# A change to a kernel

A Trainium2 kernel in raw Bass. Each change is traced through the code before it is run; then its result is given, and at the end why.

## The inputs

From the reference program:

~~~python
kernel_name = 'mk_flamingo_gated_d2_seqx_r8_0cca89'
~~~

The reference program's inputs, by name, type and shape:

~~~text
x: float32 [2, 512, 128]
ctx_1024: float32 [2, 32, 128]
mask_Bx1xSxS2_bk1: bool [2, 1, 512, 32]
g_xattn: float32 [2]
g_ffn: float32 [2]
L0_xattn_Wq: float32 [128, 128]
L0_xattn_bq: float32 [128]
L0_xattn_Wk: float32 [128, 128]
L0_xattn_bk: float32 [128]
L0_xattn_Wv: float32 [128, 128]
L0_xattn_bv: float32 [128]
L0_xattn_Wo: float32 [128, 128]
L0_xattn_bo: float32 [128]
L0_ffn_gamma1: float32 [128]
L0_ffn_Wq: float32 [128, 128]
L0_ffn_bq: float32 [128]
L0_ffn_Wdown: float32 [128, 64]
L0_ffn_bdown: float32 [64]
L0_ffn_Wup: float32 [64, 256]
L0_ffn_bup: float32 [256]
L0_ffn_Wo: float32 [128, 128]
L0_ffn_bo: float32 [128]
L0_ffn_gamma2: float32 [128]
L0_ffn_Wg: float32 [128, 8]
L0_ffn_bg: float32 [8]
L0_ffn_We: float32 [8, 128, 128]
L1_xattn_Wq: float32 [128, 128]
L1_xattn_bq: float32 [128]
L1_xattn_Wk: float32 [128, 128]
L1_xattn_bk: float32 [128]
L1_xattn_Wv: float32 [128, 128]
L1_xattn_bv: float32 [128]
L1_xattn_Wo: float32 [128, 128]
L1_xattn_bo: float32 [128]
L1_ffn_Wr: float32 [128, 64]
L1_ffn_br: float32 [64]
L1_ffn_Wup: float32 [64, 128, 32]
L1_ffn_bup: float32 [64, 32]
L1_ffn_Wgate: float32 [64, 128, 32]
L1_ffn_bgate: float32 [64, 32]
L1_ffn_Wdown: float32 [64, 32, 128]
L1_ffn_bdown: float32 [64, 128]
~~~

## The kernel

This version passes the check below. Parts that the changes do not touch are left out, as marked.

~~~python
from contextlib import ExitStack
import concourse.bass as bass
from concourse import mybir
ALU = mybir.AluOpType
ACT = mybir.ActivationFunctionType
AX = mybir.AxisListType
F32 = mybir.dt.float32
F32R = mybir.dt.float32r
U8 = mybir.dt.uint8
def at_least(eng, sem, value):
    if value > 0:
        eng.wait_ge(sem, value)
class Steps:
    def __init__(self, eng, sem):
        self.eng, self.sem, self.n = eng, sem, 0
    def mark(self, ins):
        ins.then_inc(self.sem, 1)
        self.n += 1
        return self.n
    def wait(self, n=None):
        self.eng.wait_ge(self.sem, self.n if n is None else n)
def gated_layers(nc, a, out):
    B, S, D = a["x"].shape
    C = a["ctx_1024"].shape[1]
    HD = 8
    H = D // HD
    T = B * S
    P = 128
    NT = T // P
    TB = S // P
    L = a["L0_ffn_Wdown"].shape[1]
    E0 = a["L0_ffn_We"].shape[0]
    E1, _, EH = a["L1_ffn_Wup"].shape
    G = 64
    NG = T // G
    BUDGET = NG * 16
    NC = E1 * EH // P
    EC = P // EH
    CH = P // C
    HC = H // CH
    HC9 = HD + 1
    SC = float(HD) ** -0.5
    HALF = T // 2
    GH = HALF // G
    assert P == D and B == 2 and HALF == S == 512 and 2 * E1 == P and H * C == 512
    with ExitStack() as ctx:
        def sb(name, shape, dt=F32):
            return ctx.enter_context(nc.sbuf_tensor(name, shape, dt))
        def bank(name):
            return ctx.enter_context(nc.psum_tensor(name, [P, 512], F32))
        def sem(name):
            return ctx.enter_context(nc.semaphore(name))
        x = sb("x_tok", [P, NT, D])
        ctx_in = sb("ctx_in", [B * C, D])
        bcol = sb("bcol", [P, 4])
        gcol = sb("gcol", [P, 4])
        tg = sb("tg", [P, 4])
        brow = sb("brow", [P, 8 * D + E0 + E1])
        maskt = sb("maskt", [P, NT, C], U8)
        fq_in = sb("fq_in", [P, D])
        fdown_in = sb("fdown_in", [P, L])
        fup_in = sb("fup_in", [L, 2 * D])
        bup_row = sb("bup_row", [1, 2 * D])
        bdown_col = sb("bdown_col", [L, 1])
        gam = sb("gam", [P, 2])
        fo = sb("fo", [P, D])
        wg = sb("wg", [P, E0])
        we = sb("we", [P, E0, D])
        wr = sb("wr", [P, E1])
        wup = sb("wup", [P, E1, EH])
        wgate = sb("wgate", [P, E1, EH])
        wdn = sb("wdn", [P, NC, D])
        bdn = sb("bdn", [P, 2, D])
        bug_in = sb("bug_in", [2 * NC, P])
        bug = sb("bug", [P, 2, NC])
        ident = sb("ident", [P, P])
        row0 = sb("row0", [P, P])
        headmask = sb("headmask", [P, H])
        jmask = sb("jmask", [P, CH])
        eps = sb("eps", [P, 3])
        neg = sb("neg", [P, 1])
        ones = sb("ones", [P, 512])
        swap = sb("swap", [P, P])
        samehalf = sb("samehalf", [P, P])
        low2high = sb("low2high", [P, P])
        upto = sb("upto", [P, P])
        high = sb("high", [P, 1])
        sel = sb("sel", [P, 2, NC, P], F32R)
        halfcol = sb("halfcol", [P, 2])
        sel_mark = sb("sel_mark", [P, 2])
        def before(name, shape, dt=F32):
            with nc.sbuf_tensor(name, shape, dt) as tensor:
                return tensor
        products = before("products", [P, 2, 2, H * H * HD])
        ws = before("ws", [P, NC, 2, 2, P], F32R)
        hg_high = sb("hg_high", [P, NC // 2, T])
        assert 2 * 2 * H * H * HD == NC * 2 * 2 * P == NC // 2 * T
        hg_low = sb("hg_low", [P, NC // 2, T])
        early = hg_low[:, :, :].rearrange("p c t -> p (c t)")
        def hidden_values(c, b):
            return (hg_low, hg_high)[c // (NC // 2)][:, c % (NC // 2), b * HALF:(b + 1) * HALF]
        taken = [0]
        def shared(*dims):
            n = 1
            for d in dims:
                n *= d
            part = early[:, taken[0]:taken[0] + n]
            taken[0] += n
            assert taken[0] <= NC // 2 * T
            names = "abc"[:len(dims)]
            return part.rearrange(f"p ({' '.join(names)}) -> p {' '.join(names)}", **dict(zip(names, dims)))
# ... lines 112 to 119 left out
        wqkv = sb("wqkv", [P, 3 * D])
        bqs = sb("bqs", [P, 2])
        st6 = sb("st6", [P, TB, 6])
        mv = sb("mv", [P, 4 * NT, 2])
        lnv = sb("lnv", [P, 4 * NT])
        rstd = sb("rstd", [P, 4 * NT])
        lnu = sb("lnu", [P, NT])
        ustd = sb("ustd", [P, NT])
        negm, nmr, nmu = [sb(n, [P, NT]) for n in ("negm", "nmr", "nmu")]
        y = sb("y", [P, 2, D])
        yB = shared(NT, D)
        yT = sb("yT", [P, 2, P])
        yTD = sb("yTD", [P, T])
        qT = sb("qT", [P, 2, P])
        mx = sb("mx", [P, 2, H])
        e = shared(2, 512)
        eT = shared(2, 512)
        den = sb("den", [P, 2, H])
        rec = sb("rec", [P, 2, H])
        o = sb("o", [P, 2, D])
        oT = sb("oT", [P, 2, D])
        qkv = shared(4, 3 * D)
        prod, prov = products[:, 0], products[:, 1]
        sB = sb("sB", [P, 2, H * H])
        eB = sb("eB", [P, 2, H * H])
# ... lines 145 to 150 left out
        h2 = sb("h2", [P, 2, D])
        h2T = sb("h2T", [P, P])
        gmx = sb("gmx", [P, NT])
        gex = sb("gex", [P, 2, E0])
        gsum = sb("gsum", [P, NT])
        grec = sb("grec", [P, NT])
        rmx = sb("rmx", [P, NT])
        rex = sb("rex", [P, 2, E1])
        rsum = sb("rsum", [P, NT])
        rrec = sb("rrec", [P, NT])
        rsc = sb("rsc", [P, TB, 2, E1])
        rT = sb("rT", [P, HALF])
        sort = [sb(f"sort{i}", [P, HALF]) for i in (0, 1)]
        gs = sb("gs", [P, GH])
        gmin = sb("gmin", [P, GH])
        xh = before("xh", [P, T], F32R)
        allgs = sb("allgs", [P, 2 * HALF])
        xl = before("xl", [P, T], F32R)
        junk = sb("junk", [P, 2, 2 * HALF], mybir.dt.bfloat16)
        small = sb("small", [P, 16, GH])
        lmax = sb("lmax", [1, 4])
        st2 = sb("st2", [P, 8])
        gt = sb("gt", [P, HALF])
        other = gt
        cum = sb("cum", [P, HALF])
# ... lines 176 to 180 left out
        larger = gsb[:, :, :].rearrange("p a t -> p (a t)").bitcast(mybir.dt.bfloat16).rearrange("p (k t) -> p k t", k=3)
        fsr = sb("fsr", [P, 2, HALF], F32R)
        hgate = allgs[:, :].rearrange("p (e d) -> p e d", e=E0)
        hgateT = gsb[:, 0:2, :].rearrange("p a t -> p (a t)")
        rden = sb("rden", [P, 2, TB])
        scale3 = sb("scale3", [P, 2, TB])
        fT = sb("fT", [P, T])
        diag = fT[:, :].rearrange("p (c q) -> p c q", c=GH)
        res = allgs[:, :].rearrange("p (t d) -> p t d", t=NT)
        pTA, pTB, pS0, pS1, pE0, pE1, pO, pW = [bank(n) for n in ("pTA", "pTB", "pS0", "pS1", "pE0", "pE1", "pO", "pW")]
        pS, pE = (pS0, pS1), (pE0, pE1)
        BC = (pS0, pS1, pTA, pTB)
        ld_x = [sem("ld_x0"), sem("ld_x1")]
        ld_ctx = sem("ld_ctx")
        ld_w = [[sem(f"ld_w{l}k"), sem(f"ld_w{l}qvo")] for l in (0, 1)]
        ld_gate = sem("ld_gate")
        ld_b = [sem("ld_b0"), sem("ld_b1")]
        ld_rows = [sem(f"ld_rows{k}") for k in range(3)]
        ld_mask = sem("ld_mask")
        ld_ffn0 = sem("ld_ffn0")
        ld_ffn1 = sem("ld_ffn1")
        ld_up = sem("ld_up")
        ld_bug = sem("ld_bug")
        stored = sem("stored")
        rows_zero = sem("rows_zero")
# ... lines 206 to 282 left out
        hg_pool = sem("hg_pool")
        rT_low = sem("rT_low")
        compared = sem("compared")
        counted = sem("counted")
        mask_done = sem("mask_done")
        fs_whole = sem("fs_whole")
        pick_vec = sem("pick_vec")
        pick_ps = sem("pick_ps")
        allgs_done = sem("allgs_done")
        fs_done = sem("fs_done")
        bc_ps = sem("bc_ps")
        h_done = sem("h_done")
        down_ps = sem("down_ps")
        fT_done = sem("fT_done")
        res_ps = sem("res_ps")
        res_done = sem("res_done")
        BO0, BOF, BO1, BV0, BV1, BQKV = (i * D for i in range(6))
        BG = BQKV + 3 * D
        BR = BG + E0
        SCHEDULE = []
        for stage, first, last, beside in (("A", -4, NT + 1, 0), ("B", -4, NT + 2, 6), ("C", -4, NT + 1, 6), ("D", -3, NT, 6)):
            new = [(stage, i) for i in range(first, last + 1)]
            pairs = 4 if stage == "C" else beside
            old, SCHEDULE = SCHEDULE[len(SCHEDULE) - beside:], SCHEDULE[:len(SCHEDULE) - beside]
            SCHEDULE += [step for pair in zip(old, new[:pairs]) for step in pair] + old[pairs:] + new[pairs:]
        PIECES = 8
        def piece(k):
            which, first, n = k // (PIECES // 2), k % (PIECES // 2) * (2 * NC // PIECES), 2 * NC // PIECES
            src = (wup, wgate)[which][:, first * EC:(first + n) * EC, :].rearrange("p (c j) h -> p c (j h)", c=n)
            return src, ws[:, first:first + n, which, 0, :], ws[:, first:first + n, which, 1, :]
        PARTS = 6
        def ahead(l, t):
            return l == 1 and 0 <= t < 2
        HP = 12
        UNITS = [(c, b) for c in range(NC) for b in range(2)]
        COUNTED = (0, 1, 2, 3, 4)
        COUNTS = [(c, c in COUNTED) for c in (0, 1, 5, 2, 6, 3, 4, 7)]
        SORT = []
        k = 2
        while k <= HALF:
            SORT.append((k, None))
            j = k // 4
            while j >= 1:
                SORT.append((k, j))
                j //= 2
            k *= 2
        MERGE = [(HALF, HALF // 2), (HALF, HALF // 4), (HALF, HALF // 8)]
# ... lines 330 to 332 left out
        def _(sp):
            def col(name):
                return a[name].rearrange("(n a) -> n a", a=1)
            def row(name):
                return a[name].rearrange("(a n) -> a n", a=1)
            def attention_weight(l, i):
                sp.dma_start(w_in[l][:, i, :], a[f"L{l}_xattn_" + ("Wq", "Wk", "Wv", "Wo")[i]]).then_inc(
                    ld_w[l][int(i != 1)], 16)
            xr = a["x"].rearrange("b (t p) d -> p (b t) d", p=P)
            sp.dma_start(ctx_in[:, :], a["ctx_1024"].rearrange("b s d -> (b s) d")).then_inc(ld_ctx, 16)
            for i in (1, 0):
                attention_weight(0, i)
            sp.dma_start(x[:, 0:TB, :], xr[:, 0:TB, :]).then_inc(ld_x[0], 16)
            attention_weight(0, 2)
            attention_weight(0, 3)
            sp.dma_start(x[:, TB:NT, :], xr[:, TB:NT, :]).then_inc(ld_x[1], 16)
            for i in (1, 2, 0, 3):
                attention_weight(1, i)
            sp.dma_start(bcol[:, 2:3], col("L1_xattn_bq")).then_inc(ld_b[1], 16)
            sp.dma_start(bcol[:, 3:4], col("L1_xattn_bk")).then_inc(ld_b[1], 16)
            sp.wait_ge(rows_zero, 1)
            sp.dma_start(brow[0:1, BV1:BV1 + D], row("L1_xattn_bv")).then_inc(ld_rows[1], 16)
            sp.dma_start(fdown_in[:, :], a["L0_ffn_Wdown"]).then_inc(ld_ffn0, 16)
            sp.dma_start(fup_in[:, :], a["L0_ffn_Wup"]).then_inc(ld_ffn0, 16)
            sp.dma_start(bup_row[:, :], row("L0_ffn_bup")).then_inc(ld_ffn0, 16)
            sp.dma_start(bdown_col[:, :], col("L0_ffn_bdown")).then_inc(ld_ffn0, 16)
            for i in range(2):
                sp.dma_start(gam[:, i:i + 1], col(f"L0_ffn_gamma{i + 1}")).then_inc(ld_ffn0, 16)
            sp.dma_start(fq_in[:, :], a["L0_ffn_Wq"]).then_inc(ld_ffn0, 16)
            sp.dma_start(fo[:, :], a["L0_ffn_Wo"]).then_inc(ld_ffn0, 16)
            sp.dma_start(wg[:, :], a["L0_ffn_Wg"]).then_inc(ld_ffn0, 16)
            sp.dma_start(we[:, :, :], a["L0_ffn_We"].rearrange("e d f -> d e f")).then_inc(ld_ffn0, 16)
            for i, w in enumerate(("bup", "bgate")):
                sp.dma_start(bug_in[i * NC:(i + 1) * NC, :],
                             a["L1_ffn_" + w].rearrange("(c j) h -> c (j h)", j=EC)).then_inc(ld_bug, 16)
            for name, at, n in (("L0_ffn_bq", BQKV, D), ("L0_ffn_bo", BOF, D), ("L0_ffn_bg", BG, E0),
                                ("L1_xattn_bo", BO1, D), ("L1_ffn_br", BR, E1)):
                sp.dma_start(brow[0:1, at:at + n], row(name)).then_inc(ld_rows[2], 16)
            mr = a["mask_Bx1xSxS2_bk1"].rearrange("b o (t p) c -> p (b o t) c", p=P)
            sp.dma_start(maskt[:, :, :], mr).then_inc(ld_mask, 16)
            sp.dma_start(wr[:, :], a["L1_ffn_Wr"]).then_inc(ld_ffn1, 16)
            sp.dma_start(wup[:, :, :], a["L1_ffn_Wup"].rearrange("e d h -> d e h")).then_inc(ld_up, 16)
            sp.dma_start(wgate[:, :, :], a["L1_ffn_Wgate"].rearrange("e d h -> d e h")).then_inc(ld_up, 16)
            sp.dma_start(wdn[:, :, :], a["L1_ffn_Wdown"].rearrange("(c j) h d -> (j h) c d", j=EC)).then_inc(ld_up, 16)
            sp.wait_ge(bdn_zero, 2)
            for b in range(2):
                sp.dma_start(bdn[b * E1:(b + 1) * E1, b, :], a["L1_ffn_bdown"]).then_inc(ld_up, 16)
            orr = out.rearrange("b (t p) d -> p (b t) d", p=P)
            for b in range(2):
                sp.wait_ge(res_done, TB * (b + 1))
                sp.dma_start(orr[:, b * TB:(b + 1) * TB, :], res[:, b * TB:(b + 1) * TB, :]).then_inc(stored, 16)
            sp.wait_ge(stored, 32)
        @block.gpsimd
        def _(pool):
            steps = Steps(pool, pool_steps)
            def mask_from(tile, value, *selects):
                steps.mark(nc.gpsimd.memset(tile, value))
                for op, fill, base, pattern, mult in selects:
                    steps.wait()
                    steps.mark(nc.gpsimd.affine_select(out=tile, in_=tile, compare_op=op, fill=fill, base=base,
                                                       pattern=pattern, channel_multiplier=mult))
# ... lines 394 to 403 left out
            def block_keys(l):
                pool.wait_ge(kT_done[l], 1)
                for b in range(B):
                    nc.gpsimd.tensor_tensor(
                        kblk[l][:, b, :, :],
                        kT[l][:, b * C:(b + 1) * C].unsqueeze(1).to_broadcast([P, H, C]),
                        headmask[:, :].unsqueeze(2).to_broadcast([P, H, C]), ALU.mult).then_inc(kblk_done, 1)
# ... lines 411 to 430 left out
            def mul_qk(t):
                pool.wait_ge(qkv_done, t + 1)
                at_least(pool, redqk, t - 1)
                q = qkv[:, t % 4, 0:D].rearrange("p (h d) -> p h d", h=H)
                k = qkv[:, t % 4, D:2 * D].rearrange("p (h d) -> p h d", h=H)
                nc.gpsimd.tensor_tensor(prod[:, t % 2, :].rearrange("p (h g d) -> p h g d", h=H, g=H),
                                        q.unsqueeze(2).to_broadcast([P, H, H, HD]),
                                        k.unsqueeze(1).to_broadcast([P, H, H, HD]), ALU.mult).then_inc(mulqk, 1)
            def mul_av(t):
                pool.wait_ge(eB_done, t + 1)
                at_least(pool, redav, t - 1)
                w = eB[:, t % 2, :].rearrange("p (h g) -> p h g", h=H)
                v = qkv[:, t % 4, 2 * D:3 * D].rearrange("p (d g) -> p d g", d=HD)
                nc.gpsimd.tensor_tensor(prov[:, t % 2, :].rearrange("p (h d g) -> p h d g", h=H, d=HD)[:, 0:HP],
                                        w[:, 0:HP].unsqueeze(2).to_broadcast([P, HP, HD, H]),
                                        v.unsqueeze(1).to_broadcast([P, HP, HD, H]), ALU.mult).then_inc(mulav, 1)
            def weight_low(k):
                pool.wait_ge(w_high, k + 1)
                src, high, low = piece(k)
                nc.gpsimd.tensor_tensor(low, src, high.bitcast(F32), ALU.subtract).then_inc(w_low, 1)
            def normalise_c(t):
                n = 2 * NT + t
                pool.wait_ge(rstd_done, n + 1)
                pool.wait_ge(yT_ps, n - 1)
                nc.gpsimd.tensor_scalar(y[:, n % 2, :], x[:, t, :], mv[:, n, 0:1], rstd[:, n:n + 1],
                                        ALU.subtract, ALU.mult).then_inc(yC_done, 1)
            for t in range(NT + 1):
                if t < NT:
# ... lines 459 to 469 left out
            for t in range(NT):
                pool.wait_ge(x_high, t + 1)
                pool.wait_ge(yT_done, 3 * NT + t + 1)
                cols = slice(t * P, (t + 1) * P)
                nc.gpsimd.tensor_tensor(xl[:, cols], yTD[:, cols], xh[:, cols].bitcast(F32), ALU.subtract).then_inc(x_low, 1)
            pool.wait_ge(rT_done, 2)
            nc.gpsimd.tensor_tensor(fsr[:, 1, :], rT[:, :], fsr[:, 0, :].bitcast(F32), ALU.subtract).then_inc(rT_low, 1)
            for u, (c, b) in enumerate(UNITS):
                pool.wait_ge(gsb_done, u + 1)
                if u == 0:
                    pool.wait_ge(rT_ps, 1)
                nc.gpsimd.tensor_tensor(hidden_values(c, b), gsb[:, u % 3, :], silu[:, u % 4, :],
                                        ALU.mult).then_inc(hg_pool, 1)
            pool.wait_ge(hg_pool, len(UNITS))
            for b in range(2):
                at_least(pool, sel_done, b)
                mask_from(sel_f32.rearrange("p (c j h) -> p c j h", c=NC, j=EC), 0.0,
                          (ALU.not_equal, 1.0, -b * E1, [[-EC, NC], [-1, EC], [0, EH]], 1))
                steps.wait()
                nc.gpsimd.memset(sel_mark[:, b:b + 1], 0.0).then_inc(sel_made, 1)
            pool.wait_ge(mask_done, 1)
            nc.gpsimd.tensor_tensor(fs[:, :], gt[:, :], rT[:, :], ALU.mult).then_inc(fs_whole, 1)
        @block.scalar
        def _(act):
            steps = Steps(act, act_steps)
            def col(name):
                return a[name].rearrange("(n a) -> n a", a=1)
            for i, g in enumerate(("g_xattn", "g_ffn")):
                act.dma_start(gcol[:, 2 * i:2 * i + 2], a[g].partition_broadcast(P)).then_inc(ld_gate, 16)
            act.dma_start(bcol[:, 1:2], col("L0_xattn_bk")).then_inc(ld_b[0], 16)
            act.dma_start(bcol[:, 0:1], col("L0_xattn_bq")).then_inc(ld_b[0], 16)
            act.wait_ge(rows_zero, 1)
            for name, at in (("L0_xattn_bv", BV0), ("L0_xattn_bo", BO0)):
                act.dma_start(brow[0:1, at:at + D], a[name].rearrange("(a n) -> a n", a=1)).then_inc(ld_rows[0], 16)
            nc.scalar.preload_act_table_set("exp_and_others")
            act.wait_ge(ld_gate, 32)
            nc.scalar.activation(tg[:, :], gcol[:, :], ACT.Tanh).then_inc(tg_done, 1)
            nc.scalar.preload_act_table_set("natural_log_exp_and_others")
            def setup0():
                act.wait_ge(setup_ps, 3)
                nc.scalar.activation(wT[0][:, 0, :], pE[0][:, 0:D], ACT.Copy).then_inc(wT_done, 1)
                nc.scalar.activation(wT[0][:, 2:4, :].rearrange("p i n -> p (i n)"), pE[0][:, D:3 * D],
                                     ACT.Copy).then_inc(wT_done, 1)
                act.wait_ge(ld_b[0], 32)
                steps.mark(nc.scalar.mul(bqs[:, 0:1], bcol[:, 0:1], SC))
                steps.wait()
            def weights_ready(k):
                if k in (0, 1, 2, 4):
                    act.wait_ge(part_ps, k + 1)
                if k == 0:
                    nc.scalar.activation(wT[1][:, 0:3, :].rearrange("p i n -> p (i n)"), pTB[:, P:P + 3 * D],
                                         ACT.Copy).then_inc(part_read, 1)
                elif k == 1:
                    steps.mark(nc.scalar.activation(wT[1][:, 3, :], pTB[:, P:2 * P], ACT.Copy))
                    nc.scalar.activation(bug[:, :, :].rearrange("p i c -> p (i c)"), pTB[:, 2 * P:2 * P + 2 * NC],
                                         ACT.Copy).then_inc(part_read, 1)
                    act.wait_ge(ld_b[1], 32)
                    steps.mark(nc.scalar.mul(bqs[:, 1:2], bcol[:, 2:3], SC))
                elif k == 2:
                    nc.scalar.activation(kT[1][:, :], pTB[:, P:P + B * C], ACT.Identity, bias=bcol[:, 3:4]).then_inc(kT_done[1], 1)
                    nc.scalar.activation(wdT[:, :], pTB[0:L, 2 * P:2 * P + D], ACT.Copy).then_inc(part_read, 1)
                elif k == 4:
                    kv = pTB[:, P:P + 2 * D].rearrange("p (g k d) -> p k g d", g=H, k=2)
# ... lines 533 to 568 left out
            def copy_oT(n):
                act.wait_ge(oT_ps, n + 1)
                at_least(act, w_ps, n - 1)
                nc.scalar.activation(oT[:, n % 2, :], pTB[:, 0:P], ACT.Copy).then_inc(oT_done, 1)
            def exponentials(k):
                act.wait_ge(e_shift, k + 1)
                nc.scalar.activation(e[:, k % 2, :], e[:, k % 2, :], ACT.Exp).then_inc(e_done, 1)
# ... lines 576 to 606 left out
            def normalise(t):
                act.wait_ge(rstd_done, NT + t + 1)
                k = steps.mark(nc.scalar.activation(nmu[:, t:t + 1], ustd[:, t:t + 1], ACT.Copy, scale=negm[:, t:t + 1]))
                steps.wait(std_step[t])
                steps.mark(nc.scalar.activation(nmr[:, t:t + 1], rstd[:, NT + t:NT + t + 1], ACT.Copy, scale=negm[:, t:t + 1]))
                steps.wait(k)
                at_least(act, yT_ps, NT + t - 1)
                nc.scalar.activation(y[:, t % 2, :], x[:, t, :], ACT.Identity, bias=nmu[:, t:t + 1],
                                     scale=ustd[:, t:t + 1]).then_inc(yB_ready, 1)
                steps.wait(k + 1)
                nc.scalar.activation(yB[:, t, :], x[:, t, :], ACT.Identity, bias=nmr[:, t:t + 1],
                                     scale=rstd[:, NT + t:NT + t + 1]).then_inc(yB_done, 1)
            def heads(i):
# ... lines 620 to 634 left out
                if 0 <= t < NT:
# ... lines 636 to 642 left out
                    at_least(act, h2T_ps, t - 1)
                    nc.scalar.activation(h2[:, t % 2, :], xp[:, t % 2, :], ACT.Copy, scale=rms[:, t:t + 1]).then_inc(h2_done, 1)
                if 0 <= t < NT:
                    act.wait_ge(h2T_ps, t + 1)
                    at_least(act, gl_ps, t)
                    nc.scalar.activation(h2T[:, :], pTB[:, P:2 * P], ACT.Copy).then_inc(h2T_done, 1)
                if 0 <= i + 2 < NT:
                    act.wait_ge(proj_ps, NT + i + 2 + 1)
                    at_least(act, mulav, i - 1)
                    at_least(act, mulav_vec, i - 1)
                    nc.scalar.activation(qkv[:, (i + 2) % 4, :], pS[i % 2][:, 0:3 * D], ACT.Copy).then_inc(qkv_done, 1)
                if 0 <= i + 4 < NT:
                    normalise(i + 4)
# ... lines 656 to 669 left out
            def router(i):
                if 0 <= i + 2 < NT:
                    copy_yT(3 * NT + i + 2)
                if 0 <= i < NT:
                    act.wait_ge(rmx_done, i + 1)
                    at_least(act, rsc_done, i - 1)
                    nc.scalar.activation(rex[:, i % 2, :], pS[i % 2][:, 0:E1], ACT.Exp, bias=rmx[:, i:i + 1],
                                         accum_out=rsum[:, i:i + 1]).then_inc(rex_done, 1)
# ... lines 678 to 689 left out
            act.wait_ge(rT_ps, 1)
            nc.scalar.activation(rT[:, :], pTB[:, :], ACT.Copy).then_inc(rT_done, 1)
            nc.scalar.activation(fsr[:, 0, :], pTB[:, :], ACT.Copy).then_inc(rT_done, 1)
            for u, (c, b) in enumerate(UNITS):
                act.wait_ge(up_ps, u + 1)
                if u >= 4:
                    act.wait_ge(hg_pool, u - 3)
                nc.scalar.activation(silu[:, u % 4, :], pS[b][:, :], ACT.Silu, bias=bug[:, 0, c:c + 1]).then_inc(silu_done, 1)
                act.wait_ge(gate_ps, u + 1)
                at_least(act, hg_pool, u - 2)
                nc.scalar.activation(gsb[:, u % 3, :], pE[b][:, :], ACT.Identity, bias=bug[:, 1, c:c + 1]).then_inc(gsb_done, 1)
            act.wait_ge(pick_ps, 1)
            for b in range(2):
                nc.scalar.activation(allgs[:, b * HALF:(b + 1) * HALF], (pTA, pTB)[b][:, :], ACT.Copy).then_inc(allgs_done, 1)
            for k, c in enumerate(COUNTED):
                act.wait_ge(compared, k + 1)
                at_least(act, counted, k)
                nc.scalar.activation(junk[:, 1, :], larger[:, k % 3, :], ACT.Copy,
                                     accum_out=small[:, 0, c:c + 1]).then_inc(counted, 1)
            for b in range(2):
                act.wait_ge(sel_made, b + 1)
                nc.scalar.activation(sel[:, b, :, :].rearrange("p c q -> p (c q)"), sel_f32, ACT.Copy).then_inc(sel_done, 1)
            for b in range(2):
                act.wait_ge(down_ps, b + 1)
                nc.scalar.activation(fT[:, b * HALF:(b + 1) * HALF], pE[b][:, :], ACT.Copy).then_inc(fT_done, 1)
        @block.tensor
        def _(pe):
            mm = nc.tensor.matmul
            transpose = nc.tensor.transpose
            def bias(dst, row):
                return mm(dst, row0[:, :], row, start=False, stop=True)
            def values(l, b, dst):
                mm(dst, ctx4[:, b, :, :].rearrange("p j k -> p (j k)"), wT[l][:, 2, :], start=True, stop=False)
                at = (BV0, BV1)[l]
                return bias(dst, brow[:, at:at + D])
            pe.wait_ge(consts, 1)
            pe.wait_ge(ld_ctx, 16)
            transpose(pO[:, 0:B * C], ctx_in[:, :], ident[0:B * C, 0:B * C]).then_inc(setup_ps, 1)
            pe.wait_ge(ld_w[0][0], 16)
            transpose(pE1[:, 0:D], w_in[0][:, 1, :], ident[:, :]).then_inc(setup_ps, 1)
            pe.wait_ge(ctx_done, 2)
            pe.wait_ge(wk_done, 1)
# ... lines 732 to 734 left out
            m.then_inc(setup_ps, 1)
            mm(pTA[:, 0:B * C], wT[0][:, 1, :], ctxT[:, :]).then_inc(setup_ps, 1)
            pe.wait_ge(wT_done, 2)
            pe.wait_ge(ld_rows[0], 32)
# ... lines 739 to 764 left out
            def queries_before(n):
                return min(n, NT) + min(max(n - 2 * NT, 0), NT)
            def transpose_y(n):
# ... lines 768 to 771 left out
                else:
                    pe.wait_ge(y_done, (n if n < NT else n - 2 * NT) + 1)
                if n == 0:
                    pe.wait_ge(kT_done[0], 1)
                at_least(pe, yT_done, n)
                at_least(pe, x_high, n - 3 * NT)
                at_least(pe, q_done, queries_before(n))
                transpose(pTA[:, 0:P], y[:, n % 2, :], ident[:, :]).then_inc(yT_ps, 1)
            def transpose_o(n):
                pe.wait_ge(o_done, n + 1)
                at_least(pe, oT_done, n)
                at_least(pe, part_read, min(n + 1, PARTS))
                transpose(pTB[:, 0:P], o[:, n % 2, :], ident[:, :]).then_inc(oT_ps, 1)
            def project_o(n, w, bo):
                pe.wait_ge(oT_done, n + 1)
                at_least(pe, w_read, n)
                if NT < n < 2 * NT:
                    pe.wait_ge(gex_done, n - NT)
                elif n >= 2 * NT:
                    pe.wait_ge(gex_done, NT)
                mm(pW[:, 0:D], oT[:, n % 2, :], w, start=True, stop=False)
                bias(pW[:, 0:D], bo).then_inc(w_ps, 1)
            def scores_bank_free(n):
                if n < 2:
                    pe.wait_ge(vblk_done, 2)
                    return
                st, t = divmod(n - 2, NT)
                pe.wait_ge(*((e_shift, t + 1), (qkv_done, t + 1), (e_shift, NT + t + 1), (rex_done, t + 1))[st])
# ... lines 800 to 867 left out
                def experts(half):
                    t = i - 3
                    if 0 <= t < NT:
                        at_least(pe, moe_read, t)
                        if t == 0:
                            pe.wait_ge(o_done, NT)
                        pe.wait_ge(hgT_done, 2 * t + 1 + half)
                        for k in range(half * E0 // 2, (half + 1) * E0 // 2):
                            m = mm(pO[:, P:2 * P], hgateT[:, k * P:(k + 1) * P], we[:, k, :], start=k == 0, stop=k == E0 - 1)
                        if half == 1:
                            m.then_inc(moe_ps, 1)
# ... lines 879 to 893 left out
            def router(i):
                if 0 <= i + 2 < NT:
                    transpose_y(3 * NT + i + 2)
                t = i + 1
                if 0 <= t < NT:
                    n = 3 * NT + t
                    pe.wait_ge(yT_done, n + 1)
                    scores_bank_free(n)
                    mm(pS[n % 2][:, 0:E1], yTD[:, t * P:(t + 1) * P], wr[:, :], start=True, stop=False)
                    bias(pS[n % 2][:, 0:E1], brow[:, BR:BR + E1]).then_inc(proj_ps, 1)
            for stage, i in SCHEDULE:
                if (stage, i) == ("B", -2):
# ... lines 906 to 911 left out
            def transpose_scores():
                pe.wait_ge(rsc_done, NT)
                for j in range(TB):
                    m = transpose(pTB[:, j * P:(j + 1) * P], rsc[:, j, :, :].rearrange("p b e -> p (b e)"), ident[:, :])
                m.then_inc(rT_ps, 1)
            def split_product(dst, c, which, b):
                cols = slice(b * HALF, (b + 1) * HALF)
                high, low = ws[:, c, which, 0, :], ws[:, c, which, 1, :]
                mm(dst, high, xh[:, cols], start=True, stop=False)
                mm(dst, high, xl[:, cols], start=False, stop=False)
                return mm(dst, low, xh[:, cols], start=False, stop=True)
# ... lines 923 to 927 left out
            for u, (c, b) in enumerate(UNITS):
# ... lines 929 to 932 left out
                at_least(pe, gsb_done, u - 1)
                split_product(pE[b][:, :], c, 1, b).then_inc(gate_ps, 1)
            pe.wait_ge(pick_vec, 1)
            pe.wait_ge(rT_done, 2)
            dg = diag.rearrange("p c q -> p (c q)")
            for b in range(2):
                m = mm((pTA, pTB)[b][:, :], ones[:, 0:P], dg[:, b * HALF:(b + 1) * HALF])
            m.then_inc(pick_ps, 1)
            pe.wait_ge(pick_vec, 2)
            transpose(pO[0:1, 0:P], st2[:, 0:1], ident[:, :]).then_inc(pick_ps, 1)
            pe.wait_ge(pick_vec, 3)
            mm(pO[:, 256:257], ones[0:1, 0:P], lmax[0:1, 0:1]).then_inc(pick_ps, 1)
            pe.wait_ge(pick_vec, 4)
            tie, incl = small[:, 2, :], small[:, 3, :]
            mm(pW[:, 0:GH], upto[:, :], tie, start=True, stop=False)
            mm(pW[:, 0:GH], samehalf[:, :], incl, start=False, stop=False)
            mm(pW[:, 0:GH], low2high[:, :], incl[:, GH - 1:GH].to_broadcast([P, GH]), start=False, stop=True).then_inc(pick_ps, 1)
            pe.wait_ge(pick_vec, 5)
            mm(pO[:, 0:2], swap[:, :], st2[:, 2:4]).then_inc(pick_ps, 1)
            pe.wait_ge(pick_vec, 6)
            mm(pW[:, 0:2], swap[:, :], st2[:, 4:6]).then_inc(pick_ps, 1)
            pe.wait_ge(silu_done, len(UNITS))
            pe.wait_ge(hg_pool, len(UNITS))
            pe.wait_ge(sel_done, 2)
            pe.wait_ge(allgs_done, 2)
            def spread(u):
                c, b = UNITS[u]
                at_least(pe, h_done, u - 3)
                for part in range(2):
                    if u == 0:
                        pe.wait_ge(fs_done, part + 1)
                    m = mm(BC[u % 4][:, :], sel[:, b, c, :], fsr[:, part, :], start=part == 0, stop=part == 1)
                m.then_inc(bc_ps, 1)
            for u in range(2):
                spread(u)
            for u, (c, b) in enumerate(UNITS):
                if u + 2 < len(UNITS):
                    spread(u + 2)
                if u == 3:
                    pe.wait_ge(fs_whole, 1)
                    for j in range(TB):
                        m = mm(pO[:, 2 * j:2 * j + 2], fs[:, j * P:(j + 1) * P], halfcol[:, :])
                    m.then_inc(den_ps, 1)
                pe.wait_ge(h_done, u + 1)
                mm(pE[b][:, :], wdn[:, c, :], hidden_values(c, b), start=c == 0, stop=False)
                if c == NC - 1:
                    mm(pE[b][:, :], bdn[:, b, :], fs[:, :], start=False, stop=True).then_inc(down_ps, 1)
            pe.wait_ge(h_done, len(UNITS))
            for b in range(2):
                pe.wait_ge(fT_done, b + 1)
                for j in range(TB):
                    m = transpose((pTA, pTB)[b][:, j * P:(j + 1) * P],
                                  fT[:, b * HALF + j * P:b * HALF + (j + 1) * P], ident[:, :])
                m.then_inc(res_ps, 1)
        @block.vector
        def _(dve):
            v = nc.vector
            steps = Steps(dve, vec_steps)
            v.memset(brow[:, :], 0.0).then_inc(rows_zero, 1)
            for k, val in enumerate((1e-5, 1e-11, 1e-6)):
                v.memset(eps[:, k:k + 1], val).then_inc(eps_set, 1)
            v.memset(bdn[E1:P, 0, :], 0.0).then_inc(bdn_zero, 1)
            v.memset(bdn[0:E1, 1, :], 0.0).then_inc(bdn_zero, 1)
            def masked_values(l, b, src):
                vv = src.rearrange("p (c j d) -> p c j d", c=HC, j=CH)
                v.tensor_copy(vblk[l][:, b, :, :, HD], jmask[:, :].unsqueeze(1).to_broadcast([P, HC, CH]))
                v.tensor_tensor(vblk[l][:, b, :, :, 0:HD], vv,
                                jmask[:, :].unsqueeze(1).unsqueeze(3).to_broadcast([P, HC, CH, HD]),
                                ALU.mult).then_inc(vblk_done, 1)
            def setup0():
                dve.wait_ge(setup_ps, 1)
                v.tensor_copy(ctxT[:, :], pO[:, 0:B * C]).then_inc(ctx_done, 1)
                v.tensor_copy(ctx4[:, :, :, :], pO[:, 0:B * C].rearrange("p (b k) -> p b k", b=B).unsqueeze(2)
                              .to_broadcast([P, B, CH, C])).then_inc(ctx_done, 1)
                dve.wait_ge(setup_ps, 2)
                v.tensor_copy(wT[0][:, 1, :], pE[1][:, 0:D]).then_inc(wk_done, 1)
            def weights_ready(k):
                if k in (3, 5):
# ... lines 1011 to 1016 left out
                elif k == 5:
# ... lines 1018 to 1023 left out
                    v.tensor_tensor(brow[0:1, BQKV + 2 * D:BQKV + 3 * D].rearrange("p (d g) -> p g d", g=H),
                                    kvp[:, 1], kvb[:, 1], ALU.add).then_inc(part_read, 1)
            def statistics(*tiles):
                for n in tiles:
# ... lines 1028 to 1030 left out
                for k, n in enumerate(tiles):
# ... lines 1032 to 1036 left out
                    else:
                        v.bn_aggr(mv[:, n, :], st6[:, n % TB, :]).then_inc(stats, 1)
            def normalise(n):
                t = n % NT
                dve.wait_ge(rstd_done, n + 1)
                at_least(dve, yT_ps, n - 1)
                v.tensor_scalar(y[:, n % 2, :], x[:, t, :], mv[:, n, 0:1], rstd[:, n:n + 1],
                                ALU.subtract, ALU.mult).then_inc(y_done, 1)
            def shifted_scores(l, t):
                n, k = 2 * l * NT + t, l * NT + t
# ... lines 1047 to 1239 left out
            dve.wait_ge(allgs_done, 2)
            dve.wait_ge(hg_pool, len(UNITS))
            for c, adds in COUNTS:
                if adds:
# ... lines 1244 to 1246 left out
                else:
                    steps.mark(v.tensor_scalar(junk[:, 0, :], allgs[:, :], gs[:, c:c + 1], None, ALU.is_gt, ALU.add,
                                               accum_out=count[:, c:c + 1]))
                    steps.wait()
            dve.wait_ge(counted, len(COUNTED))
            steps.mark(v.scalar_tensor_tensor(out=cand, in0=count, scalar=float(BUDGET), in1=count,
                                              op0=ALU.is_lt, op1=ALU.mult))
            steps.wait()
            v.tensor_reduce(st2[:, 0:1], cand, AX.X, ALU.max).then_inc(pick_vec, 1)
            dve.wait_ge(pick_ps, 2)
            v.tensor_reduce(lmax[0:1, 0:1], pO[0:1, 0:P], AX.X, ALU.max).then_inc(pick_vec, 1)
            dve.wait_ge(pick_ps, 3)
            steps.mark(v.tensor_scalar(tie, count, pO[:, 256:257], None, ALU.is_equal))
            steps.wait()
            v.tensor_tensor_scan(incl, ones[:, 0:GH], tie, 0.0, ALU.mult, ALU.add).then_inc(pick_vec, 1)
            dve.wait_ge(pick_ps, 4)
            steps.mark(v.scalar_tensor_tensor(out=key, in0=pW[:, 0:GH], scalar=-1.0, in1=tie, op0=ALU.add, op1=ALU.mult))
# ... lines 1264 to 1271 left out
            steps.wait()
            v.tensor_reduce(st2[:, 2:3], gsel, AX.X, ALU.min).then_inc(pick_vec, 1)
            dve.wait_ge(pick_ps, 5)
            thr, room, need = st2[:, 6:7], st2[:, 7:8], st2[:, 1:2]
# ... lines 1276 to 1278 left out
            steps.mark(v.tensor_scalar(eq[:, :], rT[:, :], thr, None, ALU.is_equal, ALU.add, accum_out=st2[:, 5:6]))
            v.tensor_scalar(gt[:, :], rT[:, :], thr, None, ALU.is_gt, ALU.add, accum_out=st2[:, 4:5]).then_inc(pick_vec, 1)
            steps.wait()
            steps.mark(v.tensor_tensor_scan(cum[:, :], ones[:, :], eq[:, :], 0.0, ALU.mult, ALU.add))
            dve.wait_ge(pick_vec, 6)
            dve.wait_ge(pick_ps, 6)
            steps.mark(v.tensor_scalar(need, pW[:, 0:1], st2[:, 4:5], -1.0, ALU.add, ALU.mult))
# ... lines 1286 to 1289 left out
            steps.wait()
            steps.mark(v.tensor_tensor(need, need, room, ALU.subtract))
            steps.wait()
            steps.mark(v.scalar_tensor_tensor(out=eq[:, :], in0=cum[:, :], scalar=need, in1=eq[:, :],
                                              op0=ALU.is_le, op1=ALU.mult))
            steps.wait()
            v.tensor_tensor(gt[:, :], gt[:, :], eq[:, :], ALU.add).then_inc(mask_done, 1)
            dve.wait_ge(mask_done, 1)
            dve.wait_ge(rT_low, 1)
            for part in range(2):
                v.tensor_tensor(fsr[:, part, :], gt[:, :], fsr[:, part, :].bitcast(F32), ALU.mult).then_inc(fs_done, 1)
            dve.wait_ge(hg_pool, len(UNITS))
            for u, (c, b) in enumerate(UNITS):
                dve.wait_ge(bc_ps, u + 1)
                part = hidden_values(c, b)
                v.tensor_tensor(part, BC[u % 4][:, :], part, ALU.mult).then_inc(h_done, 1)
                if u == 6:
                    dve.wait_ge(den_ps, 1)
                    steps.mark(v.tensor_scalar(rden[:, :, :], pO[:, 0:2 * TB].rearrange("p (j b) -> p b j", b=2),
                                               1e-6, None, ALU.add))
                    steps.wait()
                    steps.mark(v.reciprocal(scale3[:, :, :], rden[:, :, :]))
                    steps.wait()
                    steps.mark(v.tensor_scalar(rden[:, :, :], scale3[:, :, :], tg[:, 3:4], None, ALU.mult))
            steps.wait()
            for b in range(2):
                dve.wait_ge(res_ps, b + 1)
                for j in range(TB):
                    t = b * TB + j
                    v.scalar_tensor_tensor(out=res[:, t, :], in0=(pTA, pTB)[b][:, j * P:(j + 1) * P],
                                           scalar=rden[:, b, j:j + 1], in1=x[:, t, :],
                                           op0=ALU.mult, op1=ALU.add).then_inc(res_done, 1)
def kernel(**inputs):
    import numpy as _np
    import concourse.bacc as _bacc
    from concourse import mybir as _mybir
    from concourse.bass_utils import run_bass_kernel_spmd as _run
    nc = _bacc.Bacc("TRN2", target_bir_lowering=False, num_devices=1)
    arrays, args = {}, {}
    for name, value in inputs.items():
        arr = _np.ascontiguousarray(value)
        arrays[f"in_{name}"] = arr
        args[name] = nc.dram_tensor(f"in_{name}", arr.shape, _mybir.dt.from_np(arr.dtype), kind="ExternalInput").ap()
    out = nc.dram_tensor("out_0", inputs["x"].shape, _mybir.dt.float32, kind="ExternalOutput").ap()
    gated_layers(nc, args, out)
    r = _run(nc, [arrays], core_ids=[0])
    return r.results[0]["out_0"]
~~~

## The check

Each version is built for the chip and then run in the instruction-level simulator with its race detector on. The run must end, and the outputs must be finite and agree with the reference within bounds. A version can fail by a data race, a semaphore race, a deadlock, NaN or inf, wrong values, a read of memory that it has not written, or a refusal by the build. The simulator fills memory that was never written with NaN and refuses most reads of bytes that still belong to an earlier tile.

## Change 1, to the kernel above

~~~diff
--- before.py
+++ after.py
@@ -50,12 +50,16 @@
             return ctx.enter_context(nc.psum_tensor(name, [P, 512], F32))
         def sem(name):
             return ctx.enter_context(nc.semaphore(name))
+        def before(name, shape, dt=F32):
+            with nc.sbuf_tensor(name, shape, dt) as tensor:
+                return tensor
         x = sb("x_tok", [P, NT, D])
         ctx_in = sb("ctx_in", [B * C, D])
         bcol = sb("bcol", [P, 4])
         gcol = sb("gcol", [P, 4])
         tg = sb("tg", [P, 4])
-        brow = sb("brow", [P, 8 * D + E0 + E1])
+        brow = before("brow", [P, 8 * D + E0 + E1])
+        wd_high0 = sb("wd_high0", [P, 8 * D + E0 + E1], F32R)[:, 0:NC // 2 * D].rearrange("p (c d) -> p c d", d=D)
         maskt = sb("maskt", [P, NT, C], U8)
         fq_in = sb("fq_in", [P, D])
         fdown_in = sb("fdown_in", [P, L])
@@ -65,10 +69,12 @@
         gam = sb("gam", [P, 2])
         fo = sb("fo", [P, D])
         wg = sb("wg", [P, E0])
-        we = sb("we", [P, E0, D])
+        we = before("we", [P, E0, D])
+        wd_high1 = sb("wd_high1", [P, NC // 2, D], F32R)
         wr = sb("wr", [P, E1])
-        wup = sb("wup", [P, E1, EH])
-        wgate = sb("wgate", [P, E1, EH])
+        w_up_gate = before("w_up_gate", [P, 2, E1, EH])
+        wup, wgate = w_up_gate[:, 0], w_up_gate[:, 1]
+        hr = sb("hr", [P, 2, 4, HALF], F32R)
         wdn = sb("wdn", [P, NC, D])
         bdn = sb("bdn", [P, 2, D])
         bug_in = sb("bug_in", [2 * NC, P])
@@ -88,9 +94,6 @@
         sel = sb("sel", [P, 2, NC, P], F32R)
         halfcol = sb("halfcol", [P, 2])
         sel_mark = sb("sel_mark", [P, 2])
-        def before(name, shape, dt=F32):
-            with nc.sbuf_tensor(name, shape, dt) as tensor:
-                return tensor
         products = before("products", [P, 2, 2, H * H * HD])
         ws = before("ws", [P, NC, 2, 2, P], F32R)
         hg_high = sb("hg_high", [P, NC // 2, T])
@@ -129,7 +132,8 @@
         y = sb("y", [P, 2, D])
         yB = shared(NT, D)
         yT = sb("yT", [P, 2, P])
-        yTD = sb("yTD", [P, T])
+        yTD = before("yTD", [P, T])
+        wd_low0 = sb("wd_low0", [P, NC // 2, D], F32R)
         qT = sb("qT", [P, 2, P])
         mx = sb("mx", [P, 2, H])
         e = shared(2, 512)
@@ -160,7 +164,10 @@
         rrec = sb("rrec", [P, NT])
         rsc = sb("rsc", [P, TB, 2, E1])
         rT = sb("rT", [P, HALF])
-        sort = [sb(f"sort{i}", [P, HALF]) for i in (0, 1)]
+        sorts = before("sorts", [P, 2, HALF])
+        sort = [sorts[:, i, :] for i in (0, 1)]
+        wd_low1 = sb("wd_low1", [P, NC // 2, D], F32R)
+        wd = ((wd_high0, wd_high1), (wd_low0, wd_low1))
         gs = sb("gs", [P, GH])
         gmin = sb("gmin", [P, GH])
         xh = before("xh", [P, T], F32R)
@@ -190,6 +197,7 @@
         pTA, pTB, pS0, pS1, pE0, pE1, pO, pW = [bank(n) for n in ("pTA", "pTB", "pS0", "pS1", "pE0", "pE1", "pO", "pW")]
         pS, pE = (pS0, pS1), (pE0, pE1)
         BC = (pS0, pS1, pTA, pTB)
+        RESULT = (pO, pW)
         ld_x = [sem("ld_x0"), sem("ld_x1")]
         ld_ctx = sem("ld_ctx")
         ld_w = [[sem(f"ld_w{l}k"), sem(f"ld_w{l}qvo")] for l in (0, 1)]
@@ -292,6 +300,12 @@
         fs_done = sem("fs_done")
         bc_ps = sem("bc_ps")
         h_done = sem("h_done")
+        wdn_high = sem("wdn_high")
+        wdn_low = sem("wdn_low")
+        h_high = sem("h_high")
+        h_low_pool = sem("h_low_pool")
+        h_low_vec = sem("h_low_vec")
+        down_used = sem("down_used")
         down_ps = sem("down_ps")
         fT_done = sem("fT_done")
         res_ps = sem("res_ps")
@@ -314,6 +328,7 @@
         def ahead(l, t):
             return l == 1 and 0 <= t < 2
         HP = 12
+        TAIL = [(c, b) for b in range(2) for c in range(NC)]
         UNITS = [(c, b) for c in range(NC) for b in range(2)]
         COUNTED = (0, 1, 2, 3, 4)
         COUNTS = [(c, c in COUNTED) for c in (0, 1, 5, 2, 6, 3, 4, 7)]
@@ -487,8 +502,17 @@
                           (ALU.not_equal, 1.0, -b * E1, [[-EC, NC], [-1, EC], [0, EH]], 1))
                 steps.wait()
                 nc.gpsimd.memset(sel_mark[:, b:b + 1], 0.0).then_inc(sel_made, 1)
+            for k in range(2):
+                pool.wait_ge(wdn_high, k + 1)
+                nc.gpsimd.tensor_tensor(wd[1][k][:, :, :], wdn[:, k * NC // 2:(k + 1) * NC // 2, :],
+                                        wd[0][k][:, :, :].bitcast(F32), ALU.subtract).then_inc(wdn_low, 1)
             pool.wait_ge(mask_done, 1)
             nc.gpsimd.tensor_tensor(fs[:, :], gt[:, :], rT[:, :], ALU.mult).then_inc(fs_whole, 1)
+            for u in range(0, len(TAIL), 2):
+                c, b = TAIL[u]
+                pool.wait_ge(h_high, u + 1)
+                nc.gpsimd.tensor_tensor(hr[:, 1, u % 4, :], hidden_values(c, b), hr[:, 0, u % 4, :].bitcast(F32),
+                                        ALU.subtract).then_inc(h_low_pool, 1)
         @block.scalar
         def _(act):
             steps = Steps(act, act_steps)
@@ -706,12 +730,22 @@
                 at_least(act, counted, k)
                 nc.scalar.activation(junk[:, 1, :], larger[:, k % 3, :], ACT.Copy,
                                      accum_out=small[:, 0, c:c + 1]).then_inc(counted, 1)
+            act.wait_ge(pick_vec, 1)
+            for k in range(2):
+                nc.scalar.activation(wd[0][k][:, :, :], wdn[:, k * NC // 2:(k + 1) * NC // 2, :], ACT.Copy).then_inc(wdn_high, 1)
             for b in range(2):
                 act.wait_ge(sel_made, b + 1)
                 nc.scalar.activation(sel[:, b, :, :].rearrange("p c q -> p (c q)"), sel_f32, ACT.Copy).then_inc(sel_done, 1)
-            for b in range(2):
+            def transposed_result(b):
                 act.wait_ge(down_ps, b + 1)
                 nc.scalar.activation(fT[:, b * HALF:(b + 1) * HALF], pE[b][:, :], ACT.Copy).then_inc(fT_done, 1)
+            for u, (c, b) in enumerate(TAIL):
+                act.wait_ge(h_done, u + 1)
+                at_least(act, down_used, u - 3)
+                nc.scalar.activation(hr[:, 0, u % 4, :], hidden_values(c, b), ACT.Copy).then_inc(h_high, 1)
+                if u == NC + 5:
+                    transposed_result(0)
+            transposed_result(1)
         @block.tensor
         def _(pe):
             mm = nc.tensor.matmul
@@ -956,34 +990,44 @@
             pe.wait_ge(sel_done, 2)
             pe.wait_ge(allgs_done, 2)
             def spread(u):
-                c, b = UNITS[u]
+                c, b = TAIL[u]
                 at_least(pe, h_done, u - 3)
                 for part in range(2):
                     if u == 0:
                         pe.wait_ge(fs_done, part + 1)
                     m = mm(BC[u % 4][:, :], sel[:, b, c, :], fsr[:, part, :], start=part == 0, stop=part == 1)
                 m.then_inc(bc_ps, 1)
-            for u in range(2):
+            def result(b):
+                pe.wait_ge(fT_done, b + 1)
+                for j in range(TB):
+                    m = transpose(RESULT[b][:, j * P:(j + 1) * P],
+                                  fT[:, b * HALF + j * P:b * HALF + (j + 1) * P], ident[:, :])
+                m.then_inc(res_ps, 1)
+            for u in range(4):
                 spread(u)
-            for u, (c, b) in enumerate(UNITS):
-                if u + 2 < len(UNITS):
-                    spread(u + 2)
+            pe.wait_ge(wdn_low, 2)
+            for u, (c, b) in enumerate(TAIL):
+                if u + 4 < len(TAIL):
+                    spread(u + 4)
                 if u == 3:
                     pe.wait_ge(fs_whole, 1)
                     for j in range(TB):
                         m = mm(pO[:, 2 * j:2 * j + 2], fs[:, j * P:(j + 1) * P], halfcol[:, :])
                     m.then_inc(den_ps, 1)
-                pe.wait_ge(h_done, u + 1)
-                mm(pE[b][:, :], wdn[:, c, :], hidden_values(c, b), start=c == 0, stop=False)
+                k, cc = divmod(c, NC // 2)
+                pe.wait_ge(h_high, u + 1)
+                mm(pE[b][:, :], wd[0][k][:, cc, :], hr[:, 0, u % 4, :], start=c == 0, stop=False)
+                mm(pE[b][:, :], wd[1][k][:, cc, :], hr[:, 0, u % 4, :], start=False, stop=False)
+                if u % 2 == 0:
+                    pe.wait_ge(h_low_pool, u // 2 + 1)
+                else:
+                    pe.wait_ge(h_low_vec, u // 2 + 1)
+                mm(pE[b][:, :], wd[0][k][:, cc, :], hr[:, 1, u % 4, :], start=False, stop=False).then_inc(down_used, 1)
                 if c == NC - 1:
                     mm(pE[b][:, :], bdn[:, b, :], fs[:, :], start=False, stop=True).then_inc(down_ps, 1)
-            pe.wait_ge(h_done, len(UNITS))
-            for b in range(2):
-                pe.wait_ge(fT_done, b + 1)
-                for j in range(TB):
-                    m = transpose((pTA, pTB)[b][:, j * P:(j + 1) * P],
-                                  fT[:, b * HALF + j * P:b * HALF + (j + 1) * P], ident[:, :])
-                m.then_inc(res_ps, 1)
+                if u == NC + 6:
+                    result(0)
+            result(1)
         @block.vector
         def _(dve):
             v = nc.vector
@@ -1299,11 +1343,24 @@
             for part in range(2):
                 v.tensor_tensor(fsr[:, part, :], gt[:, :], fsr[:, part, :].bitcast(F32), ALU.mult).then_inc(fs_done, 1)
             dve.wait_ge(hg_pool, len(UNITS))
-            for u, (c, b) in enumerate(UNITS):
+            def low_part(u):
+                if u > 0 and u % 2 == 1:
+                    dve.wait_ge(h_high, u + 1)
+                    v.tensor_tensor(hr[:, 1, u % 4, :], hidden_values(*TAIL[u]), hr[:, 0, u % 4, :].bitcast(F32),
+                                    ALU.subtract).then_inc(h_low_vec, 1)
+            def results(b):
+                dve.wait_ge(res_ps, b + 1)
+                for j in range(TB):
+                    t = b * TB + j
+                    v.scalar_tensor_tensor(out=res[:, t, :], in0=RESULT[b][:, j * P:(j + 1) * P],
+                                           scalar=rden[:, b, j:j + 1], in1=x[:, t, :],
+                                           op0=ALU.mult, op1=ALU.add).then_inc(res_done, 1)
+            for u, (c, b) in enumerate(TAIL):
                 dve.wait_ge(bc_ps, u + 1)
                 part = hidden_values(c, b)
                 v.tensor_tensor(part, BC[u % 4][:, :], part, ALU.mult).then_inc(h_done, 1)
-                if u == 6:
+                low_part(u - 1)
+                if u == 7:
                     dve.wait_ge(den_ps, 1)
                     steps.mark(v.tensor_scalar(rden[:, :, :], pO[:, 0:2 * TB].rearrange("p (j b) -> p b j", b=2),
                                                1e-6, None, ALU.add))
@@ -1311,14 +1368,11 @@
                     steps.mark(v.reciprocal(scale3[:, :, :], rden[:, :, :]))
                     steps.wait()
                     steps.mark(v.tensor_scalar(rden[:, :, :], scale3[:, :, :], tg[:, 3:4], None, ALU.mult))
-            steps.wait()
-            for b in range(2):
-                dve.wait_ge(res_ps, b + 1)
-                for j in range(TB):
-                    t = b * TB + j
-                    v.scalar_tensor_tensor(out=res[:, t, :], in0=(pTA, pTB)[b][:, j * P:(j + 1) * P],
-                                           scalar=rden[:, b, j:j + 1], in1=x[:, t, :],
-                                           op0=ALU.mult, op1=ALU.add).then_inc(res_done, 1)
+                    steps.wait()
+                if u == NC + 12:
+                    results(0)
+            low_part(len(TAIL) - 1)
+            results(1)
 def kernel(**inputs):
     import numpy as _np
     import concourse.bacc as _bacc
~~~

### Trace

1. The diff in order.
 - Allocation: `before` moves up. `wd_high0` follows freed `brow`, `wd_high1` follows `we`, `hr` follows the merged `w_up_gate`, `wd_low0` follows `yTD`, and `wd_low1` follows the merged `sorts`.
 - Names: `RESULT = (pO, pW)`, six semaphores, and `TAIL`, which orders units b-major.
 - Pool: two `wdn` low parts before `fs`, then even-unit low parts into `hr[:, 1]`.
 - ACT: `wdn` high parts, a high-part loop into `hr[:, 0]`, and `transposed_result`.
 - PE: four spreads ahead, three F32R matmuls per unit, and `result(0)` after u == 22.
 - DVE: `low_part`, `rden` moved to u == 7, `results(0)` at u == 28.

2. Sizes. `2 * 2 * H * H * HD` with H = 16, HD = 8 is 8192, so `NC // 2 * T` with T = 1024 gives NC = 16. E1 = 64, EH = 32, and E0 = 8 from the `hgate` view. `brow` has 1096 words and `wd_high0` the same, with 1024 used as [P, 8, 128]. `we` and `wd_high1` have 1024 each. `w_up_gate` has 2*64*32 = 4096 and `hr` 2*4*512 = 4096. `yTD`/`wd_low0` and `sorts`/`wd_low1` have 1024 each. Each new tensor covers just its freed predecessor, and SBUF growth is nil.

3. Are the old contents dead at the first new write? ACT writes `wd[0]` after `act.wait_ge(pick_vec, 1)`, having already passed `pick_ps` 1.
 - `brow` is last read by the router bias matmul on PE, and `we` by `experts`. Both precede the `transpose_scores`, `split_product` and `pick_ps` work on PE, which the Trainium skill says finishes its matmuls in program order. ACT's `pick_ps` wait therefore covers both.
 - `yTD` is read by router matmuls and by Pool's `xl` subtraction; `x_low` and the hidden products come between that and `wdn_high`.
 - `wup` and `wgate` go through `piece(k)`; their reads end before the up and gate matmuls use `ws`, far ahead of `h_high` 1.

4. Is `sort` dead by then? The lines of `exchange` and the definitions around 176 to 180 (where `eq` may live) are left out. The printed lines show only `sort` itself renamed, with `diag` from the sorted groups ready at `pick_vec` 1. No printed line reads `sort` later; the verdict does not rest on an unseen alias.

5. Has `wdn` landed for ACT, which did not read it before? Its DMA increments `ld_up`. The wait is in left-out lines, but the passing PE read `wdn` in the tail, and every PE line from `pe.wait_ge(pick_vec, 1)` on is printed without an `ld_up` wait. The ordering must therefore reach PE before that point or through a later wait such as `silu_done`, `hg_pool`, `sel_done`, `allgs_done`, or `h_done`. The up and gate matmuls need the same `ld_up` weights via `w_low`, and ACT is downstream of those through `gate_ps`. A count short of all DMAs would already leave the weights uncertain. Pool's read follows `wdn_high`. No fault shows here.

6. New operands. ACT and Pool write F32R from SBUF, as they do for `sel` and `xl`; DVE does so for `fsr`. Each F32R matmul pairs F32R with F32R; the final `bdn`, `fs` pair is F32 with F32 into the same fp32 PSUM bank. Pool touches no PSUM. Legal throughout.

7. Slot reuse in `hr`. At u = 0 to 3 `at_least(act, down_used, u - 3)` waits for nothing. At u = 4 it waits for 1, that is, unit 0's third matmul. That matmul waited for its low part, so the subtract reading `hr[:, 0, 0, :]` has also finished. Pool at u = 4 and DVE for u = 5 write `hr[:, 1]` behind `h_high` u + 1, which carries that same wait. At u = 31 ACT needs `down_used` 28, unit 27. WAR closes on all three engines.

8. Low-part counts. Pool handles u = 0, 2, ..., 30, and PE expects `u // 2 + 1`: 1, 2, ..., 16. DVE's `low_part(1)` is first, and PE at u = 1 expects 1; `low_part(31)` after the loop gives 16. `low_part(-1)` is stopped by `u > 0`. Each semaphore has one incrementing engine. DVE's reread of its own hidden tile waits for `h_high`, which ACT raises after `h_done`; the read-after-write is thus semaphore-ordered, as needed.

9. Could the loop stall? PE at u runs `spread(u + 4)`, needing `h_done` u + 1. DVE at u needs `bc_ps` u + 1.
 - First: four spreads precede the loop; DVE 0 raises `h_done` 1, ACT raises `h_high` 1, Pool supplies low 0, and PE proceeds.
 - Middle: DVE at 16 needs spread 16 from PE trip 12, which needs `h_low_pool` and earlier odd parts, through 11, made at DVE trip 12. DVE then runs `low_part(15)`, needing `h_high` 16, for which ACT needs `down_used` 12; PE unit 11 supplies it.
 - ACT at 21 waits for `down_ps` 1 from PE unit 15, whose low part came at DVE 16. PE at 22 needs `h_high` 23, raised after `transposed_result(0)`, and then `fT_done` 1 is met.
 - DVE at 28 waits for `res_ps` 1; PE reaches `result(0)` after 22, while DVE has made low parts through 27. Satisfied.
 - Last: `low_part(31)` lets PE end; `down_ps` 2, `fT_done` 2, `res_ps` 2 follow.

10. Startup on Pool and ACT. Pool's selector b = 1 waits for `sel_done` 1; ACT reaches it after the `wdn` copies, which need nothing from Pool. Pool then makes both low copies and `fs`, before PE's `fs_whole` wait at u == 3. DVE at 7 needs `den_ps`, issued in that same PE trip, 3, after spread 7. No cycle.

11. PSUM banks. BC rotates pS0, pS1, pTA, pTB; spread u waits for `h_done` u - 3, which is DVE unit u - 4 on that bank. Initial readers of pS and pTA/pTB are closed by `silu_done` and `allgs_done`; pE by `hg_pool`, after `gsb`. ACT reads pE0 after `down_ps` 1, when PE writes only pE1. Does `result(0)` hit DVE's `rden` read of pO? That read finishes at `steps.wait()` in trip 7, and PE at 22 stands behind `h_high` 23 and so `h_done` 23. pW's last pick read precedes `mask_done`. Its next PE write is `result(1)`. No same-bank overlap.

12. Accumulation. Each b has `start=c == 0` once on pE[b], and the bank is private, so no other clear strikes it. High*high + low*high + high*low keeps nearly the fp32 product; c and k = c // 8 match `cc` in both weight halves. `den` needs `halfcol` and `fs` only.

13. Outputs. `res` overlays `allgs`, whose counting readers finished before the picks (`counted` waited). `fT` overlays `diag`, read before `pick_ps` 1. `rden` is followed by `steps.wait()` before `results(0)`. SP waits for `res_done` 4 and 8, matching the batches.

14. No failure follows from the printed lines. The riskiest new access is `wd_low1` over `sorts`, bounded by `act.wait_ge(compared, k + 1)` through `wdn_high`. The next is `result(0)` into pO, closed by `steps.wait()` after `rden` and the `h_high` chain. The forecast is a pass, with residual doubt over left-out users of the reused storage.

Verdict before the run: it passes the check (chance of passing: 83 in 100).

### Result

The version passed the check.

## Why change 1 passed

A near version failed with a data race:

~~~text
RaceCondition: Single-core race (core 0)
WRITE(fup_in) without proper synchronization with prior op WRITE(brow) that updates ld_rows0 to 16, but this WRITE only waited on ld_rows0 >= 0. Both are SDMA packets (numbered per (queue, engine) ring, over the whole run, in the order their producers registered them): prior is packets on HWDGE queue of Activation (qActDynamicHW) engines 0 (#4 on engine 0); current is packets on HWDGE queue of SP (qSPDynamicHW) engines 0,1,2,3,4,5,6,7,8,9,10,11,12,13,14,15 (#15 on engine 0): different DMA queues, and nothing but a waited semaphore orders packets across queues. Remedy: wait the earlier DMA's se [cut]
[cut]
~~~

From that version to this one:

~~~diff
--- before.py
+++ after.py
@@ -60,4 +60,5 @@
         tg = sb("tg", [P, 4])
         brow = before("brow", [P, 8 * D + E0 + E1])
+        wd_high0 = sb("wd_high0", [P, 8 * D + E0 + E1], F32R)[:, 0:NC // 2 * D].rearrange("p (c d) -> p c d", d=D)
         maskt = sb("maskt", [P, NT, C], U8)
         fq_in = sb("fq_in", [P, D])
@@ -69,5 +70,4 @@
         fo = sb("fo", [P, D])
         wg = sb("wg", [P, E0])
-        wd_high0 = sb("wd_high0", [P, NC // 2, D], F32R)
         we = before("we", [P, E0, D])
         wd_high1 = sb("wd_high1", [P, NC // 2, D], F32R)
~~~

`before("brow", ...)` opens and closes its allocation at once, so the next `sb` calls take the same bytes. What matters is who comes next. Here `wd_high0` follows immediately with the same `[P, 8 * D + E0 + E1]`, 1096 words, of which only 1024 are viewed. It fills the hole exactly. Its first write is ACT's copy after `act.wait_ge(pick_vec, 1)`, behind `act.wait_ge(pick_ps, 1)` and thus behind PE's earlier `bias` reads of `brow`.

In the near version `wd_high0`, with 1024 words, stood after `fo` and `wg`, so `maskt`, `fq_in`, `fdown_in` and `fup_in` fell into the freed 4384 bytes. They are loaded early. SP loads `fup_in` after only `sp.wait_ge(rows_zero, 1)`, while ACT's queue loads rows into `brow` under `ld_rows[0]`. The message names this pair: `WRITE(fup_in)` against `WRITE(brow)` "that updates ld_rows0 to 16", likely the `BV0` row, which ACT issues first, at words 384 to 511. The rule comes from the message, "nothing but a waited semaphore orders packets across queues"; the DMA skill page likewise leaves only the completion semaphore.

On a chip. No chip run of this version is shown, and a pass in the simulator leaves that open.

The trace in hindsight. The forecast was right. Step 2 decided it: `brow` and `wd_high0` are both 1096 words and adjacent, so "Each new tensor covers just its freed predecessor". Step 3 supplies the lifetime half through `pick_ps`. Step 14 ranks `wd_low1` over `sorts` as riskiest, whereas the near run shows `brow`'s place among early DMA targets to be the fragile one. Step 4 (left-out `exchange` and aliases) and step 5 (unseen `ld_up` wait) rested on lines not printed; the pass settles both for the simulator only. The counts in steps 7 to 9 recompute: `down_used` 28 at u = 31, 16 low parts per engine, `down_ps` 1 before ACT's u = 21 ends.

To carry over. When a tensor's allocation is released early so that a later one can reuse it, check that the first write of the later one waits for the old tensor's last use, and that the next allocation fills the whole hole or the first write of whatever else lands there waits for that last use too; otherwise tensors declared next, for example loaded by DMA from another queue, can land on live bytes without a semaphore between them.
